# A change to a kernel

A Trainium2 kernel in Tile for eight cores. Each change is traced through the code before it is run; then its result is given, and at the end why.

## The inputs

From the reference program:

~~~python
kernel_name = 'mk_macaron_d1_jaxref_r8_df00b2'
~~~

The reference program's inputs, by name, type and shape, before any split over the cores:

~~~text
L0_attn_x: bfloat16 [4, 512, 128]
L0_attn_Wq: bfloat16 [128, 128]
L0_attn_Wk: bfloat16 [128, 128]
L0_attn_Wv: bfloat16 [128, 128]
L0_ffn_ln1_g: bfloat16 [128]
L0_ffn_ln1_b: bfloat16 [128]
L0_ffn_ln2_g: bfloat16 [128]
L0_ffn_ln2_b: bfloat16 [128]
L0_ffn_wq: bfloat16 [128, 128]
L0_ffn_bq: bfloat16 [128]
L0_ffn_wk: bfloat16 [128, 128]
L0_ffn_bk: bfloat16 [128]
L0_ffn_wv: bfloat16 [128, 128]
L0_ffn_bv: bfloat16 [128]
L0_ffn_wo: bfloat16 [128, 128]
L0_ffn_bo: bfloat16 [128]
L0_ffn_gate_w: bfloat16 [128, 8]
L0_ffn_gate_b: bfloat16 [8]
L0_ffn_w1: bfloat16 [8, 128, 512]
L0_ffn_b1: bfloat16 [8, 512]
L0_ffn_w2: bfloat16 [8, 512, 128]
L0_ffn_b2: bfloat16 [8, 128]
~~~

## The kernel

This version passes the check below.

~~~python
import math
import concourse.bass as bass
from concourse import mybir
from concourse.libnrt import (
    TRN2_NUM_CORES_PER_NODE as NODE,
    PhysicalAddress,
    get_dma_mask_from_physical,
    logical_to_physical_core_id,
)
from concourse.kernels.custom_comms.operand import DstId, remote_transfer
F32 = mybir.dt.float32
F16 = mybir.dt.float16
BF = mybir.dt.bfloat16
I32 = mybir.dt.int32
U32 = mybir.dt.uint32
A = mybir.ActivationFunctionType
O = mybir.AluOpType
X = mybir.AxisListType.X
EPS = 1e-5
SH = 0.25
NEG = -30000.0
C1 = 35.0
RMAX, RMIN = 1e30, 1e-30
TINY = 1e-37
W2 = 8
ISQ8 = 1.0 / math.sqrt(8.0)
ISQ128 = 1.0 / math.sqrt(128.0)
NE = 8
E = mybir.EngineType
def input_shard_spec():
    return {}
def _arms(tc, engines):
    for arm in tc.SwitchCoreId(engines, n=2 * NODE):
        yield arm, arm.logical % 8
def _send(cc, arm, rank, sem, src, dst, n_eng):
    base = arm.logical - arm.logical % 8
    pd = logical_to_physical_core_id(base + rank, arm.node_id_4, trn_type="TRN2")
    m = get_dma_mask_from_physical(arm.pa.phys, pd)
    es = [e for e in range(16) if m >> e & 1][:n_eng]
    assert len(es) == n_eng
    pa = PhysicalAddress.from_phys(pd)
    cc.remote_dma_fused(
        [
            remote_transfer(
                dst_ids=[DstId(rid=pa.rid, pnc=pa.pnc)],
                dma_engine_mask=sum(1 << e for e in es),
                remote_sem=sem.sem,
                src=src,
                dst=dst,
            )
        ]
    )
QC = [0, 2]
PH = [[0, 1], [2, 3]]
class Kern:
    def __init__(self, tc, ins, out, cp, wp, ps_s, ps_m, ps_v):
        self.tc, self.nc, self.ins, self.out = tc, tc.nc, ins, out
        self.cp, self.wp, self.ps_s, self.ps_m, self.ps_v = cp, wp, ps_s, ps_m, ps_v
    def mps(self, shape, dt=F32):
        return self.ps_m.tile(shape, dt, tag="m", name="m")
    def load(self):
        nc, tc, cp, ins = self.nc, self.tc, self.cp, self.ins
        p = lambda n: ins["L0_ffn_" + n]
        w = {n: cp.tile([128, 128], BF, name=n) for n in ("wk", "wq", "wv", "wo", "Wq", "Wk", "Wv")}
        self.w = w
        self.vb = cp.tile([128, 8], BF, name="vb")
        self.gw = cp.tile([128, 8], BF, name="gw")
        self.row = cp.tile([1, 128 + 8], BF, name="row")
        o = 0
        self.b1b = [cp.tile([128, 2048], BF, name=f"b1b{i}") for i in range(2)]
        self.b2n = cp.tile([8, 128], BF, name="b2n")
        self.bor, o = self.row[:, o : o + 128], o + 128
        self.gbr = self.row[:, o : o + 8]
        self.w1 = [cp.tile([128, 4, 512], BF, name=f"w1{i}") for i in range(2)]
        self.w2 = cp.tile([128, 8, 4, 128], BF, name="w2")
        one = lambda ap: ap.rearrange("(o n) -> o n", o=1)
        col = lambda eng, i, n: eng.dma_start(out=self.vb[:, i : i + 1], in_=p(n)[:].rearrange("(p o) -> p o", o=1))
        xd = ins["L0_attn_x"]
        S, G = nc.sync, nc.gpsimd
        col(G, 2, "ln2_g")
        col(G, 3, "ln2_b")
        for arm, r in _arms(tc, [mybir.EngineType.SP]):
            h = r & 1
            for i, b in enumerate((h, 1 - h, 2 + h, 3 - h)):
                S.dma_start(out=self.xb[i][:], in_=xd[r // 2, b * 128 : b * 128 + 128, :])
                if i == 0:
                    col(S, 0, "ln1_g")
                    col(S, 1, "ln1_b")
                    col(S, 4, "bq")
                    S.dma_start(out=w["wk"][:], in_=p("wk")[:, :])
                    S.dma_start(out=w["wq"][:], in_=p("wq")[:, :])
        S.dma_start(out=w["wv"][:], in_=p("wv")[:, :])
        for i in range(2):
            S.dma_start(out=self.w1[i][:], in_=p("w1")[4 * i : 4 * i + 4, :, :].rearrange("e h f -> h e f"))
            S.dma_start(out=self.b1b[i][:], in_=one(p("b1")[4 * i : 4 * i + 4, :].flatten()).to_broadcast([128, 2048]))
        S.dma_start(out=w["wo"][:], in_=p("wo")[:, :])
        col(S, 5, "bv")
        S.dma_start(out=self.bor, in_=one(p("bo")[:]))
        S.dma_start(out=self.gw[:], in_=p("gate_w")[:, :])
        S.dma_start(out=self.gbr, in_=one(p("gate_b")[:]))
        S.dma_start(out=self.w2[:], in_=p("w2")[:, :, :].rearrange("e (p c) h -> p e c h", c=4))
        S.dma_start(out=self.b2n[:], in_=p("b2")[:, :])
        for n in ("Wq", "Wk", "Wv"):
            S.dma_start(out=w[n][:], in_=ins["L0_attn_" + n][:, :])
    def consts(self):
        nc, tc, cp = self.nc, self.tc, self.cp
        G, V = nc.gpsimd, nc.vector
        nc.scalar.preload_act_table_set("natural_log_exp_and_others")
        mk = cp.tile([128, 4, 4], F16, name="mk")
        G.memset(mk[:], 1.0)
        G.affine_select(out=mk[:], in_=mk[:], compare_op=O.is_ge, fill=0.0, base=0, pattern=[[-8, 4], [-32, 4]], channel_multiplier=1)
        G.affine_select(out=mk[:], in_=mk[:], compare_op=O.is_ge, fill=0.0, base=7, pattern=[[8, 4], [32, 4]], channel_multiplier=-1)
        self.ident = cp.tile([128, 128], F16, name="ident")
        G.memset(self.ident[:], 1.0)
        G.affine_select(out=self.ident[:], in_=self.ident[:], compare_op=O.is_equal, fill=0.0, base=0, pattern=[[-1, 128]], channel_multiplier=1)
        self.warm = cp.tile([128, 512], F16, name="warm")
        V.memset(self.warm[:], 0.0)
        self.eps = cp.tile([128, 2], F32, name="epst")
        V.memset(self.eps[:, 0:1], EPS)
        V.memset(self.eps[:, 1:2], EPS * EPS)
        self.mc1 = cp.tile([128, 1], F32, name="mc1")
        V.memset(self.mc1[:], -C1)
        self.mh2 = cp.tile([128, 4], F32, name="mh2")
        V.memset(self.mh2[:], -0.5)
        self.one1 = cp.tile([1, 128], F16, name="one1")
        V.memset(self.one1[:], 1.0)
        self.onesh = cp.tile([1, 128], F16, name="onesh")
        V.memset(self.onesh[:], 1.0 / (128.0 * SH))
        self.R = cp.tile([128, 68], F32, name="R")
        V.memset(self.R[:], 1.0)
        self.vaug = [[cp.tile([128, 8, 2, 9], F16, name=f"vaug{f}{c}") for c in range(4)] for f in range(2)]
        self.vaug2 = [cp.tile([128, 129], F16, name=f"vaug2{c}") for c in range(4)]
        for c in range(4):
            V.memset(self.vaug[0][c][:], 1.0)
        self.vec = cp.tile([128, 6], F32, name="vec")
        self.g1, self.b1, self.g2, self.b2, self.bq, self.bv = (self.vec[:, i : i + 1] for i in range(6))
        self.M = cp.tile([128, 16, 128], F16, name="M")
        self.mk = mk
    def masks(self, gs):
        for g in gs:
            self.nc.vector.tensor_copy(self.M[:, 4 * g : 4 * g + 4, :], self.mk[:, :, g].unsqueeze(2).to_broadcast([128, 4, 128]))
    def consts1(self):
        G = self.nc.gpsimd
        self.nc.vector.tensor_copy(self.vec[:, 0:2], self.vb[:, 0:2])
        G.tensor_copy(self.vec[:, 4:5], self.vb[:, 4:5])
    def consts2(self):
        nc, tc, cp = self.nc, self.tc, self.cp
        G, V = nc.gpsimd, nc.vector
        G.tensor_copy(self.vec[:, 2:4], self.vb[:, 2:4])
        self.identb = cp.tile([128, 128], BF, name="identb")
        G.tensor_copy(self.identb[:], self.ident[:])
        self.iot = cp.tile([128, 8], F32, name="iot")
        G.iota(self.iot[:], pattern=[[1, 8]], base=0, channel_multiplier=0, allow_small_or_imprecise_dtypes=True)
        self.mask0 = cp.tile([128, 2, 2, 128], F16, name="mask0")
        G.memset(self.mask0[:], 0.0)
        for i in range(2):
            G.affine_select(out=self.mask0[:, i, i, :], in_=self.mask0[:, i, i, :], compare_op=O.is_ge, fill=NEG, base=0, pattern=[[1, 128]], channel_multiplier=-1)
        for arm, r in _arms(tc, [mybir.EngineType.Pool]):
            h = r & 1
            G.memset(self.mask0[:, 0, 1, :], NEG if h else 0.0)
            G.memset(self.mask0[:, 1, 0, :], 0.0 if h else NEG)
        for c in range(4):
            G.memset(self.vaug2[c][:], 1.0)
            G.memset(self.vaug[1][c][:], 1.0)
    def fill(self, t, rhs, k):
        for _ in range(k if t else 0):
            self.nc.tensor.matmul(t[:, 0, 0:128], lhsT=self.warm[:, 0:128], rhs=rhs, start=True, stop=True)
    def warm_up(self, k):
        for i in range(k):
            n = 2 if i == k - 1 or not i else 1
            self.nc.tensor.matmul(self.V[:, 0:n, :], lhsT=self.warm[:, 0:128], rhs=self.warm[:, 0 : n * 160], start=True, stop=True, skip_group_check=True)
    def prep_attn2(self):
        nc, cp = self.nc, self.cp
        t = self.mps([128, 2, 128], BF)
        nc.tensor.transpose(t[:, 0, :], self.w["Wq"][:], self.identb[:])
        nc.tensor.transpose(t[:, 1, :], self.w["Wk"][:], self.identb[:])
        wt = cp.tile([128, 2, 128], BF, name="wqkT")
        nc.vector.tensor_copy(wt[:], t[:])
        a = self.mps([128, 128])
        nc.tensor.matmul(a[:], lhsT=wt[:, 0, :], rhs=wt[:, 1, :], start=True, stop=True)
        self.A2 = cp.tile([128, 128], F16, name="A2")
        nc.vector.tensor_scalar(self.A2[:], a[:], ISQ128, None, op0=O.mult)
    def prep_out(self):
        nc, cp = self.nc, self.cp
        b = self.mps([1, 128])
        nc.tensor.matmul(b[:], lhsT=self.vb[:, 5:6], rhs=self.w["wo"][:], start=True, stop=False)
        nc.tensor.matmul(b[:], lhsT=self.one1[:, 0:1], rhs=self.bor, start=False, stop=True)
        self.bo2 = cp.tile([1, 128], F16, name="bo2")
        nc.vector.tensor_copy(self.bo2[:], b[:])
    def prep_moe(self):
        nc, cp = self.nc, self.cp
        d = cp.tile([128, 1], F32, name="dcol")
        nc.gpsimd.tensor_scalar(d[:], self.b2, 1.0 / SH, None, op0=O.mult)
        nc.gpsimd.tensor_tensor(d[:], d[:], self.g2, op=O.subtract)
        nc.gpsimd.tensor_scalar(d[:], d[:], 1.0 / 128.0, None, op0=O.mult)
        D = cp.tile([128, 128], F16, name="Dm")
        nc.gpsimd.tensor_scalar(D[:], self.ident[:], self.g2, d[:], op0=O.mult, op1=O.add)
        self.W1 = [cp.tile([128, 512], F16, name=f"W1s{e}") for e in range(8)]
        self.GW = cp.tile([128, 8], F16, name="GWs")
        for e in range(8):
            c = self.mps([128, 512])
            nc.tensor.matmul(c[:], lhsT=D[:], rhs=self.w1[e // 4][:, e % 4, :], start=True, stop=True)
            nc.vector.scalar_tensor_tensor(self.W1[e][:], self.b1b[e // 4][:, e % 4 * 512 : e % 4 * 512 + 512], 1.0 / (128.0 * SH), c[:], op0=O.mult, op1=O.add)
            yield
        g = self.mps([128, 8])
        nc.tensor.matmul(g[:], lhsT=D[:], rhs=self.gw[:], start=True, stop=False)
        nc.tensor.matmul(g[:], lhsT=self.onesh[:], rhs=self.gbr, start=False, stop=True)
        nc.vector.tensor_copy(self.GW[:], g[:])
        self.prep_attn2()
        self.prep_out()
        yield
    def stats(self, mv, src, n=128):
        nc = self.nc
        st = self.wp.tile([128, 6], F32, tag="st", name="st", bufs=6)
        nc.vector.bn_stats(st[0:n], src)
        nc.vector.bn_aggr(mv, st[0:n])
    def rstd(self, out, var, n=128, k=1, double=False, act=True):
        nc = self.nc
        l = self.wp.tile([128, 4], F32, tag="ln", name="ln", bufs=8)[0:n, 0:k]
        if act:
            bias = self.eps[0:n, 1:2] if double else self.eps[0:n, 0:1]
            nc.scalar.activation(l, var, A.Ln, scale=1.0 + EPS if double else 1.0, bias=bias)
            nc.scalar.activation(out, l, A.Exp, scale=-0.5)
        else:
            if double:
                nc.vector.tensor_scalar(l, var, 1.0 + EPS, EPS * EPS, op0=O.mult, op1=O.add)
            else:
                nc.vector.tensor_scalar(l, var, EPS, None, op0=O.add)
            nc.gpsimd.tensor_tensor(out, l, self.mh2[0:n, 0:k], op=O.pow)
    def new_ffn(self, f, xs, qc, tag=""):
        cp = self.cp
        s = type("S", (), {})()
        s.f, s.xs, s.qc = f, xs, qc
        s.kT = [cp.tile([128, 128], F16, name=f"kT{tag}{f}{c}") for c in range(4)]
        s.Q = [cp.tile([128, 16, 128], F16, name=f"Q{tag}{f}{t}") for t in range(len(qc))]
        s.h0 = [cp.tile([128, 128], F32, name=f"h0{tag}{f}{t}") for t in range(len(qc))]
        s.tag = tag
        s.started = [False] * 2
        s.st, s.sums = {}, {}
        return s
    def front_mv(self, s, cs):
        k = len(cs)
        mv = self.cp.tile([128, k, 2], F32, name=f"mvf{s.tag}{s.f}{cs[0]}")
        r = self.cp.tile([128, k], F32, name=f"rf{s.tag}{s.f}{cs[0]}")
        r0 = self.cp.tile([128, k], F32, name=f"r0f{s.tag}{s.f}{cs[0]}")
        for i, c in enumerate(cs):
            self.stats(mv[:, i, :], s.xs[c])
            s.st[c] = (mv[:, i, 0:1], r[:, i : i + 1], r0[:, i : i + 1])
        s.sums[cs[0]] = mv, r, r0
    def front_rstd(self, s, cs, act):
        k = len(cs)
        mv, r, r0 = s.sums[cs[0]]
        self.rstd(r[:], mv[:, :, 1], k=k, double=True, act=act)
        self.rstd(r0[:], mv[:, :, 1], k=k, act=act)
    def front_stats(self, s, cs, act):
        self.front_mv(s, cs)
        self.front_rstd(s, cs, act)
    def front(self, s, c, act, between=None):
        nc, wp = self.nc, self.wp
        x = s.xs[c]
        mu, r1, r0 = s.st[c]
        xn = wp.tile([128, 128], F16, tag="xnf", name="xnf", bufs=4)
        nc.vector.tensor_scalar(xn[:], x, mu, r1, op0=O.subtract, op1=O.mult)
        tp = self.mps([128, 128], F16)
        nc.tensor.transpose(tp[:], xn[:], self.ident[:])
        if between:
            between()
        hnT = wp.tile([128, 128], F16, tag="hnT", name="hnT", bufs=3)
        if act:
            nc.scalar.activation(hnT[:], tp[:], A.Identity, scale=self.g1, bias=self.b1)
        else:
            nc.vector.tensor_scalar(hnT[:], tp[:], self.g1, self.b1, op0=O.mult, op1=O.add)
        qt = s.qc.index(c) if c in s.qc else None
        n = 128 if qt is not None else 0
        kq = self.mps([128, 2, 128])
        if n:
            nc.tensor.matmul(kq[:, 0, 0:n], lhsT=self.w["wq"][:], rhs=hnT[:, 0:n], start=True, stop=True)
        nc.tensor.matmul(kq[:, 1, :], lhsT=self.w["wk"][:], rhs=hnT[:], start=True, stop=True)
        if between:
            self.warm_up(W2)
        if n:
            qb = wp.tile([128, 128], F16, tag="qb", name="qb")
            nc.vector.tensor_scalar(qb[:], kq[:, 0, 0:n], self.bq, ISQ8, op0=O.add, op1=O.mult)
        def heads(gs):
            for g in gs:
                hs = slice(4 * g, 4 * g + 4)
                eng = nc.vector if qt == 0 or s.tag else nc.gpsimd
                eng.tensor_tensor(s.Q[qt][:, hs, :], qb[:].unsqueeze(1).to_broadcast([128, 4, n]), self.M[:, hs, :], op=O.mult)
        if act:
            nc.scalar.copy(s.kT[c][:], kq[:, 1, :])
        else:
            nc.vector.tensor_copy(s.kT[c][:], kq[:, 1, :])
        if n:
            heads((0, 1))
        v = self.mps([128, 128])
        nc.tensor.matmul(v[:], lhsT=hnT[:], rhs=self.w["wv"][:], start=True, stop=True)
        nc.vector.tensor_copy(self.vaug[s.f][c][:, :, :, 0:8], v[:].rearrange("p (a h d) -> p a h d", h=2, d=8))
        if n:
            heads((2, 3))
        if n:
            nc.gpsimd.tensor_scalar(s.h0[qt][:], x[0:n], mu[0:n], r0[0:n], op0=O.subtract, op1=O.mult)
    def exp_step(self, s, qt, c, gp):
        nc, wp = self.nc, self.wp
        pv = self.pv[qt]
        if not s.started[qt]:
            s.started[qt] = True
            nc.vector.memset(self.V[:, qt, :], TINY)
        S = self.ps_s.tile([128, 2, 512], F32, tag="S", name="S")
        for gg in range(2):
            h = 4 * (2 * gp + gg)
            nc.tensor.matmul(S[:, gg, :], lhsT=s.kT[c][:], rhs=s.Q[qt][:, h : h + 4, :].rearrange("p j q -> p (j q)"), start=True, stop=True)
        P = wp.tile([128, 8, 128], BF, tag="P", name="P", bufs=6)
        nc.scalar.activation(P[:].rearrange("p h q -> p (h q)"), S[:].rearrange("p g q -> p (g q)"), A.Exp, bias=self.mc1[:])
        va = self.vaug[s.f][c][:].rearrange("p a h e -> p a (h e)")
        for i in range(8):
            pr, hp = 4 * gp + i // 2, i % 2
            nc.tensor.matmul(pv[:, pr, 9 * hp : 9 * hp + 9], lhsT=P[:, i, :], rhs=va[:, pr, 8 * hp : 8 * hp + 9], start=False, stop=False, skip_group_check=True)
    def steps(self, s, qt, cs):
        for c in cs:
            for gp in (0, 1):
                self.exp_step(s, qt, c, gp)
                yield
    def tail(self, s, qt, dst, act, on_act, wide=False, hook=None):
        nc, wp = self.nc, self.wp
        pv = self.pv[qt % 2]
        c0 = s.f * 32 + qt % 2 * 16
        rec = self.R[:, c0 : c0 + 16].rearrange("p (a h) -> p a h", h=2)
        nc.vector.reciprocal(rec, pv[:, :, 8:10])
        on = wp.tile([128, 8, 2, 8], F16, tag="on", name="on")
        nc.vector.tensor_tensor(on[:], pv.rearrange("p a (h e) -> p a h e", h=2)[:, :, :, 0:8], rec.unsqueeze(3).to_broadcast([128, 8, 2, 8]), op=O.mult)
        dm = self.ps_s.tile([128, 2, 512], F32, tag="S", name="S") if wide else None
        self.fill(dm, on[:].rearrange("p a h d -> p (a h d)"), 5)
        pr = self.mps([128, 128])
        nc.tensor.matmul(pr[:], lhsT=self.one1[:], rhs=self.bo2[:], start=True, stop=False)
        tp = self.mps([128, 128], F16)
        nc.tensor.transpose(tp[:], on[:].rearrange("p a h d -> p (a h d)"), self.ident[:])
        oT = wp.tile([128, 128], F16, tag="oT", name="oT")
        nc.vector.tensor_copy(oT[:], tp[:])
        nc.tensor.matmul(pr[:], lhsT=oT[:], rhs=self.w["wo"][:], start=False, stop=True)
        self.fill(dm, oT[:], 20)
        xff = wp.tile([128, 128], F32, tag="xff", name="xff")
        nc.vector.tensor_tensor(xff[:], pr[:], s.h0[qt][:], op=O.add)
        if hook:
            hook[0]()
        yield
        mv = wp.tile([128, 2], F32, tag="mv2", name="mv2")
        self.stats(mv[:], xff[:])
        r2 = wp.tile([128, 1], F32, tag="r2", name="r2")
        self.rstd(r2[:], mv[:, 1:2], act=act)
        xn2 = wp.tile([128, 128], F16, tag="xn2", name="xn2")
        nc.vector.tensor_scalar(xn2[:], xff[:], mv[:, 0:1], r2[:], op0=O.subtract, op1=O.mult)
        tp2 = self.mps([128, 128], F16)
        nc.tensor.transpose(tp2[:], xn2[:], self.ident[:])
        self.fill(dm, xn2[:], 4)
        xsT = wp.tile([128, 128], F16, tag="xsT", name="xsT")
        nc.vector.tensor_scalar(xsT[:], tp2[:], SH, None, op0=O.add)
        yield
        if wide:
            base = self.base(s, qt, xff)
            with self.tc.manual_schedule(engines={E.PE, E.DVE, E.Activation, E.Pool}):
                self.moe_wide(base, xsT, dst, hook and hook[1])
            yield
            return
        mids = {}
        def mid(e):
            mids[e] = self.mps([128, 4, 128])
            self.mid(mids[e][:], e, xsT)
        lg = self.gate(xsT)
        mid(0)
        g = self.onehot(lg)
        acc = self.base(s, qt, xff)[:]
        yield
        for e in range(8):
            mr = self.relu(mids[e][:], e in on_act)
            if e < 7:
                mid(e + 1)
            acc = self.combine(e, self.down(e, mr), g, acc, dst)
            if e == 0:
                mhT = self.mhT(g)
            if e == 2:
                acc = self.add_b2(mhT, acc)
            yield
    def mid(self, m, e, xsT):
        for c in range(4):
            self.nc.tensor.matmul(m[:, c, :], lhsT=self.W1[e][:, c::4], rhs=xsT[:], start=True, stop=True)
    def gate(self, xsT):
        lg = self.mps([128, 8])
        self.nc.tensor.matmul(lg[:], lhsT=xsT[:], rhs=self.GW[:], start=True, stop=True)
        return lg
    def onehot(self, lg):
        nc, wp = self.nc, self.wp
        lgs = wp.tile([128, 8], F32, tag="lgs", name="lgs")
        nc.vector.tensor_copy(lgs[:], lg[:])
        mx = wp.tile([128, 8], F32, tag="mx", name="mx")
        nc.vector.max(mx[:], lgs[:])
        ix = wp.tile([128, 8], U32, tag="ix", name="ix")
        nc.vector.max_index(ix[:], mx[:], lgs[:])
        ixf = wp.tile([128, 1], F32, tag="ixf", name="ixf")
        nc.gpsimd.tensor_copy(ixf[:], ix[:, 0:1])
        mh = wp.tile([128, 8], F32, tag="mh", name="mh")
        nc.gpsimd.tensor_scalar(mh[:], self.iot[:], ixf[:], 0.5, op0=O.is_equal, op1=O.mult)
        mh16 = wp.tile([128, 8], F16, tag="mh16", name="mh16")
        nc.gpsimd.tensor_copy(mh16[:], mh[:])
        return mh, mh16
    def base(self, s, qt, xff):
        base = self.wp.tile([128, 128], F32, tag="base", name="base")
        self.nc.vector.scalar_tensor_tensor(base[:], xff[:], 0.5, s.xs[s.qc[qt]], op0=O.mult, op1=O.add)
        return base
    def relu(self, m, on_act):
        mr = self.wp.tile([128, 4, 128], F16, tag="mr", name="mr", bufs=6)
        if on_act:
            self.nc.scalar.activation(mr[:], m, A.Relu)
        else:
            self.nc.vector.tensor_scalar(mr[:], m, 0.0, None, op0=O.max)
        return mr
    def down(self, e, mr):
        y = self.mps([128, 128])
        for c in range(4):
            self.nc.tensor.matmul(y[:], lhsT=mr[:, c, :], rhs=self.w2[:, e, c, :], start=(c == 0), stop=(c == 3))
        return y
    def combine(self, e, y, g, acc, dst):
        nxt = dst if e == 7 else self.wp.tile([128, 128], F32, tag="acc", name="acc", bufs=4)[:]
        self.nc.vector.scalar_tensor_tensor(nxt, y[:], g[0][:, e : e + 1], acc, op0=O.mult, op1=O.add)
        return nxt
    def mhT(self, g):
        mt = self.mps([8, 128], F16)
        self.nc.tensor.transpose(mt[:], g[1][:], self.ident[:])
        mhT = self.wp.tile([8, 128], F16, tag="mhT", name="mhT")
        self.nc.vector.tensor_copy(mhT[:], mt[:])
        return mhT
    def add_b2(self, mhT, acc):
        bs = self.mps([128, 128])
        self.nc.tensor.matmul(bs[:], lhsT=mhT[:], rhs=self.b2n[:], start=True, stop=True)
        a2 = self.wp.tile([128, 128], F32, tag="acc", name="acc", bufs=4)
        self.nc.vector.tensor_tensor(a2[:], bs[:], acc, op=O.add)
        return a2[:]
    def moe_wide(self, base, xsT, dst, hook):
        mids = {}
        def mid2(e):
            m = self.ps_s.tile([128, 2, 4, 128], F32, tag="S", name="S")
            for i in range(2):
                mids[e + i] = m[:, i]
                self.mid(m[:, i], e + i, xsT)
        lg = self.gate(xsT)
        mid2(0)
        mid2(2)
        g = self.onehot(lg)
        if hook:
            hook()
        mr = {}
        r = lambda e, a: mr.update({e: self.relu(mids[e], a)})
        r(0, True)
        r(1, False)
        r(2, True)
        y0 = self.down(0, mr[0])
        mid2(4)
        r(3, False)
        y1 = self.down(1, mr[1])
        acc = self.combine(0, y0, g, base[:], dst)
        r(4, True)
        y2 = self.down(2, mr[2])
        acc = self.combine(1, y1, g, acc, dst)
        mhT = self.mhT(g)
        mid2(6)
        r(5, False)
        y3 = self.down(3, mr[3])
        acc = self.combine(2, y2, g, acc, dst)
        r(6, True)
        y4 = self.down(4, mr[4])
        acc = self.combine(3, y3, g, acc, dst)
        r(7, True)
        y5 = self.down(5, mr[5])
        acc = self.combine(4, y4, g, acc, dst)
        acc = self.add_b2(mhT, acc)
        y6 = self.down(6, mr[6])
        acc = self.combine(5, y5, g, acc, dst)
        y7 = self.down(7, mr[7])
        acc = self.combine(6, y6, g, acc, dst)
        self.combine(7, y7, g, acc, dst)
    def attn2_x(self, c, act):
        nc, wp = self.nc, self.wp
        x = self.x1[c][:]
        mv = wp.tile([128, 2], F32, tag="mvf", name="mvf", bufs=4)
        r = wp.tile([128, 1], F32, tag="r1f", name="r1f", bufs=4)
        self.stats(mv[:], x)
        self.rstd(r[:], mv[:, 1:2], act=act)
        xn = wp.tile([128, 128], F16, tag="xnf", name="xnf", bufs=4)
        nc.vector.tensor_scalar(xn[:], x, mv[:, 0:1], r[:], op0=O.subtract, op1=O.mult)
        tp = self.mps([128, 128], F16)
        nc.tensor.transpose(tp[:], xn[:], self.ident[:])
        nc.vector.tensor_copy(self.xT[c][:], tp[:])
    def attn2(self, ph, act):
        nc, wp = self.nc, self.wp
        x1 = self.x1
        cs = PH[ph]
        for c in cs:
            self.attn2_x(c, act)
            yield
        nq = 128 * len(cs)
        GT = wp.tile([128, 256], F16, tag="GT", name="GT")
        for i, c in enumerate(cs):
            g = self.mps([128, 128])
            nc.tensor.matmul(g[:], lhsT=self.A2[:], rhs=self.xT[c][:], start=True, stop=True)
            nc.vector.tensor_copy(GT[:, i * 128 : i * 128 + 128], g[:])
        ks = list(range(cs[-1] + 1))
        P = wp.tile([128, 4, 256], BF, tag="P2", name="P2")
        Ss = []
        for kp in (cs,) if ph == 0 else (PH[0], cs):
            S = self.mps([128, 2, 256])
            Ss.append((kp, S))
            diag = kp is cs
            if diag:
                nc.tensor.matmul(S[:].rearrange("p a b -> p (a b)"), lhsT=self.ident[:], rhs=self.mask0[:].rearrange("p a b q -> p (a b q)"), start=True, stop=False, skip_group_check=True)
            for i, k in enumerate(kp):
                nc.tensor.matmul(S[:, i, :], lhsT=self.xT[k][:], rhs=GT[:], start=not diag, stop=True, skip_group_check=True)
        for c in cs:
            v = self.mps([128, 128])
            nc.tensor.matmul(v[:], lhsT=self.xT[c][:], rhs=self.w["Wv"][:], start=True, stop=True)
            nc.vector.tensor_copy(self.vaug2[c][:, 0:128], v[:])
        for kp, S in Ss:
            nc.scalar.activation(P[:, kp[0] : kp[0] + 2, :], S[:], A.Exp)
        yield
        for i, c in enumerate(cs):
            o = self.mps([128, 129])
            for k in ks:
                nc.tensor.matmul(o[:], lhsT=P[:, k, i * 128 : i * 128 + 128], rhs=self.vaug2[k][:], start=(k == 0), stop=(k == ks[-1]))
            rec = self.R[:, 64 + c : 65 + c]
            nc.vector.reciprocal(rec, o[:, 128:129])
            nc.vector.scalar_tensor_tensor(self.x2[c][:], o[:, 0:128], rec, x1[c][:], op0=O.mult, op1=O.add)
            yield
    def forward(self):
        nc, tc, cp = self.nc, self.tc, self.cp
        self.x1 = [cp.tile([128, 128], F32, name=f"x1{c}") for c in range(4)]
        self.x2 = [cp.tile([128, 128], F32, name=f"x2{c}") for c in range(4)]
        self.xT = [cp.tile([128, 128], F16, name=f"xT{c}") for c in range(4)]
        res = [cp.tile([128, 128], BF, name=f"res{t}") for t in range(2)]
        allr = [cp.tile([128, 8, 128], BF, name=f"allr{t}") for t in range(2)]
        bad = cp.tile([1, 1], F32, name="bad")
        allf = cp.tile([1, 8], F32, name="allf")
        self.xb = [cp.tile([128, 128], BF, name=f"xb{i}") for i in range(4)]
        x1 = self.x1
        xdst = [x1[1][:], x1[3][:]]
        self.V = self.ps_v.tile([128, 2, 160], F32, name="V")
        self.pv = [self.V[:, i, :].rearrange("p (a e) -> p a e", e=20) for i in range(2)]
        with tc.collective(replica_groups=[list(range(8))], shared_outs=xdst + [a[:] for a in allr] + [allf[:]], sems=5) as cc:
            def send1(qt):
                for arm, r in _arms(tc, [mybir.EngineType.Pool]):
                    _send(cc, arm, r ^ 1, cc.sems[qt], x1[QC[qt]][:], xdst[qt], 16)
            def send_flag():
                hi = cp.tile([128, 68], F32, name="f_hi")
                lo = cp.tile([128, 68], F32, name="f_lo")
                nc.gpsimd.tensor_scalar(hi[:], self.R[:], RMAX, None, op0=O.is_gt)
                nc.gpsimd.tensor_scalar(lo[:], self.R[:], RMIN, None, op0=O.is_lt)
                nc.gpsimd.tensor_tensor(hi[:], hi[:], lo[:], op=O.add)
                nc.vector.tensor_reduce(lo[:, 0:1], hi[:], axis=X, op=O.max)
                nc.gpsimd.tensor_reduce(bad[:], lo[:, 0:1], axis=mybir.AxisListType.XYZWC, op=O.max)
                for arm, r in _arms(tc, [mybir.EngineType.Pool]):
                    _send(cc, arm, 0, cc.sems[4], bad[:], allf[:, r : r + 1], 1)
            flag = cp.tile([1, 1], I32, name="flag")
            self.flag = flag
            def take_flags():
                for arm, r in _arms(tc, [mybir.EngineType.Pool]):
                    if r == 0:
                        cc.wait_inc(cc.sems[4], 8, acquire=[allf[:]])
                        nc.gpsimd.tensor_reduce(flag[:], allf[:], axis=mybir.AxisListType.XYZWC, op=O.max)
                    else:
                        nc.gpsimd.memset(flag[:], 0)
            def send2(qt):
                for arm, r in _arms(tc, [mybir.EngineType.Pool]):
                    _send(cc, arm, 0, cc.sems[2 + qt], res[qt][:], allr[qt][:, r, :], NE)
            xs1 = [t[:] for t in self.xb]
            s1 = self.new_ffn(0, xs1, QC)
            s2 = self.new_ffn(1, [t[:] for t in self.x2], QC)
            def chain1(qt, act, on_act, fact, wide=False):
                while "prep" not in done:
                    yield
                yield from self.tail(s1, qt, x1[QC[qt]][:], act, on_act, wide)
                send1(qt)
                yield
                while qt and f"a{qt - 1}" not in done:
                    yield
                cc.wait_inc(cc.sems[qt], 16, acquire=[xdst[qt]])
                yield from self.attn2(qt, True)
                done.add(f"a{qt}")
                self.front_stats(s2, PH[qt], fact)
                for c in PH[qt]:
                    self.front(s2, c, fact)
                    yield
            def chain2(qt, act, on_act, wide):
                yield from self.tail(s2, qt, res[qt][:], act, on_act, wide, (send_flag, take_flags) if qt else None)
                send2(qt)
                yield
            def chain_prep():
                for c in (2, 3):
                    self.front(s1, c, False)
                    yield
                g = self.prep_moe()
                while next(g, "end") != "end":
                    next(g, "end")
                    yield
            done, live = set(), []
            def start(name, gen):
                live.append((name, gen))
                next(gen)
            def tick():
                for it in list(live):
                    if next(it[1], "end") == "end":
                        live.remove(it)
                        done.add(it[0])
            def exps(s, items):
                for qt, cs, need, after in items:
                    while not all(n in done for n in need):
                        tick()
                    for _ in self.steps(s, qt, cs):
                        tick()
                    for name, g in after:
                        start(name, g())
            def early():
                self.consts1()
                self.masks([2, 3])
                self.warm_up(5)
                self.front_mv(s1, [1, 2, 3])
            with tc.manual_schedule(engines={E.DVE, E.Activation, E.PE, E.Pool, E.SP}):
                self.consts()
                self.load()
                self.warm_up(25)
                self.masks([0])
                self.front_stats(s1, [0], True)
                self.masks([1])
                self.front(s1, 0, True, early)
                self.front_rstd(s1, [1, 2, 3], True)
                self.consts2()
                self.front(s1, 1, False)
            start("prep", chain_prep())
            C = [lambda q=q, a=a: chain1(q, *a) for q, a in enumerate(((False, (1, 3, 5, 7), True), (True, (0, 2, 4, 6), True, True)))]
            D = [lambda q=q, a=a: chain2(q, *a) for q, a in enumerate(((False, (5, 7), False), (True, (0, 2, 4, 6), True)))]
            exps(s1, [(0, [0], [], []), (0, [1, 2, 3], [], [("c0", C[0])]), (1, range(4), [], [("c1", C[1])])])
            exps(s2, [(0, [0, 1], ["c0"], []), (0, [2, 3], ["c1"], [("d0", D[0])]), (1, range(4), [], [("d1", D[1])])])
            while live:
                tick()
            for arm, r in _arms(tc, [mybir.EngineType.Pool, mybir.EngineType.SP]):
                if r == 0:
                    for qt in range(2):
                        n, lo = 128, 256 * qt
                        cc.wait_inc(cc.sems[2 + qt], 8 * NE, acquire=[allr[qt][:]])
                        for h in range(2):
                            nc.sync.dma_start(
                                out=self.out[:, lo + h * n : lo + h * n + n, :].rearrange("b p f -> p b f"),
                                in_=allr[qt][:, h::2, :],
                            )
    def safe_softmax(self, S, nk, m0, P):
        nc, wp = self.nc, self.wp
        m = wp.tile([128, 2], F32, tag="sm", name="sm")
        nc.vector.tensor_reduce(m[:, 0:m0], S, axis=X, op=O.max)
        n = wp.tile([128, 2], F32, tag="sn", name="sn")
        nc.vector.tensor_scalar(n[:, 0:m0], m[:, 0:m0], -1.0, None, op0=O.mult)
        for i in range(m0):
            nc.scalar.activation(P[:, i, :], S[:, i, :], A.Exp, bias=n[:, i : i + 1])
    def safe_T(self, P, nk):
        nc, wp = self.nc, self.wp
        t = self.mps([128, 4, 128], F16)
        for c in range(nk):
            nc.tensor.transpose(t[:, c, :], P[:, c * 128 : c * 128 + 128], self.ident[:])
        T = wp.tile([128, 4, 128], F16, tag="sT", name="sT")
        nc.vector.tensor_copy(T[:, 0:nk, :], t[:, 0:nk, :])
        return T
    def safe_ffn(self, s, dst, after):
        nc, wp = self.nc, self.wp
        self.front_stats(s, [0, 1, 2, 3], True)
        for c in range(4):
            self.front(s, c, False)
        for qt in range(4):
            pv = self.pv[qt % 2]
            nc.vector.memset(self.V[:, qt % 2, :], 0.0)
            for pr in range(8):
                S = self.ps_s.tile([128, 2, 512], F32, tag="S", name="S")
                for hp in range(2):
                    for c in range(4):
                        nc.tensor.matmul(S[:, hp, c * 128 : c * 128 + 128], lhsT=s.Q[qt][:, 2 * pr + hp, :], rhs=s.kT[c][:], start=True, stop=True)
                P = wp.tile([128, 2, 512], F16, tag="sP", name="sP")
                self.safe_softmax(S[:], 512, 2, P)
                for hp in range(2):
                    T = self.safe_T(P[:, hp, :], 4)
                    for c in range(4):
                        va = self.vaug[s.f][c][:].rearrange("p a h e -> p a (h e)")
                        nc.tensor.matmul(pv[:, pr, 9 * hp : 9 * hp + 9], lhsT=T[:, c, :], rhs=va[:, pr, 8 * hp : 8 * hp + 9], start=False, stop=False, skip_group_check=True)
            for _ in self.tail(s, qt, dst(qt), True, ()):
                pass
            after(qt)
    def safe(self):
        nc, tc, cp, wp = self.nc, self.tc, self.cp, self.wp
        rows = [0, 1, 2, 3]
        xd = self.ins["L0_attn_x"]
        v = nc.values_load(self.flag[0:1, 0:1], min_val=0, max_val=2)
        with tc.If(v != 0):
            mask = cp.tile([128, 128], F32, name="smask")
            nc.gpsimd.memset(mask[:], 0.0)
            nc.gpsimd.affine_select(out=mask[:], in_=mask[:], compare_op=O.is_ge, fill=NEG, base=0, pattern=[[-1, 128]], channel_multiplier=1)
            xs = [cp.tile([128, 128], BF, name=f"sx{c}") for c in rows]
            s1 = self.new_ffn(0, [t[:] for t in xs], rows, "s")
            s2 = self.new_ffn(1, [t[:] for t in self.x2], rows, "s")
            with tc.For_i(0, 4, 1) as b:
                for c in rows:
                    nc.sync.dma_start(out=xs[c][:], in_=xd[bass.ds(b, 1), c * 128 : c * 128 + 128, :].rearrange("b p f -> p (b f)"))
                self.safe_ffn(s1, lambda qt: self.x1[qt][:], lambda qt: None)
                for c in rows:
                    self.attn2_x(c, True)
                    t = self.mps([128, 128])
                    nc.tensor.matmul(t[:], lhsT=self.xT[c][:], rhs=self.w["Wv"][:], start=True, stop=True)
                    nc.vector.tensor_copy(self.vaug2[c][:, 0:128], t[:])
                    g = self.mps([128, 128])
                    nc.tensor.matmul(g[:], lhsT=self.A2[:], rhs=self.xT[c][:], start=True, stop=True)
                    GT = wp.tile([128, 128], F16, tag="sG", name="sG")
                    nc.vector.tensor_copy(GT[:], g[:])
                    S = self.ps_s.tile([128, 2, 512], F32, tag="S", name="S")
                    for k in range(c + 1):
                        nc.tensor.matmul(S[:, 0, k * 128 : k * 128 + 128], lhsT=GT[:], rhs=self.xT[k][:], start=True, stop=True)
                    diag = S[:, 0, c * 128 : c * 128 + 128]
                    nc.vector.tensor_tensor(diag, diag, mask[:], op=O.add)
                    nk = 128 * (c + 1)
                    P = wp.tile([128, 2, 512], F16, tag="sP", name="sP")
                    self.safe_softmax(S[:, 0:1, 0:nk], nk, 1, P[:, 0:1, 0:nk])
                    T = self.safe_T(P[:, 0, :], c + 1)
                    o = self.mps([128, 129])
                    for k in range(c + 1):
                        nc.tensor.matmul(o[:], lhsT=T[:, k, :], rhs=self.vaug2[k][:], start=(k == 0), stop=(k == c))
                    rec = wp.tile([128, 1], F32, tag="srec", name="srec")
                    nc.vector.reciprocal(rec[:], o[:, 128:129])
                    nc.vector.scalar_tensor_tensor(self.x2[c][:], o[:, 0:128], rec[:], self.x1[c][:], op0=O.mult, op1=O.add)
                ro = [wp.tile([128, 128], BF, tag="sro", name="sro", bufs=4) for _ in rows]
                self.safe_ffn(
                    s2,
                    lambda qt: ro[qt][:],
                    lambda qt: nc.sync.dma_start(out=self.out[bass.ds(b, 1), qt * 128 : qt * 128 + 128, :].rearrange("b p f -> p (b f)"), in_=ro[qt][:]),
                )
def kernel(tc, ins, outs):
    nc = tc.nc
    PS = bass.MemoryType.PSUM
    with (
        tc.tile_pool(name="cp", bufs=1) as cp,
        tc.tile_pool(name="wp", bufs=2) as wp,
        tc.tile_pool(name="ps_s", bufs=2, space=PS) as ps_s,
        tc.tile_pool(name="ps_m", bufs=3, space=PS) as ps_m,
        tc.tile_pool(name="ps_v", bufs=1, space=PS) as ps_v,
    ):
        k = Kern(tc, ins, outs[0], cp, wp, ps_s, ps_m, ps_v)
        k.forward()
        k.safe()
~~~

## The check

Each version is built for the chip and then run in the instruction-level simulator with its race detector on. The run must end, and the outputs must be finite and agree with the reference within bounds. A version can fail by a data race, a semaphore race, a deadlock, NaN or inf, wrong values, a read of memory that it has not written, or a refusal by the build. The simulator fills memory that was never written with NaN and refuses most reads of bytes that still belong to an earlier tile. Tile gives a tile its slot at its first write; tiles of one tag take their slots in the order in which the code first writes them, while other ready work may be reordered; a deadlock over slots is found when the kernel is built. The race detector takes semaphore waits and drains, with what follows from them, as order. Queue order serves between TensorE's matmuls and transposes, except in the row-tile case below; on another engine it does not order a compute instruction's write after an earlier compute instruction's read, whatever the distance. It also counts as data races, when nothing orders them, two engines on one PSUM bank and 32-partition quadrant, reads included; two matmuls from different row tiles of one tiling mode into one bank and quadrant; and two Pool instructions in which different Q7 cores both read or both write the same 16 partitions, the cores being counted from each operand's start partition. A wait on an engine's compute instruction covers its earlier compute instructions. Most reads of SBUF or PSUM bytes last written under another tensor's name are refused, padding included.

## Change 1, to the kernel above

~~~diff
--- before.py
+++ after.py
@@ -450,28 +450,28 @@
         mr = {}
         r = lambda e, a: mr.update({e: self.relu(mids[e], a)})
         r(0, True)
-        r(1, False)
-        r(2, True)
+        r(2, False)
         y0 = self.down(0, mr[0])
-        mid2(4)
+        r(1, True)
         r(3, False)
         y1 = self.down(1, mr[1])
+        mid2(4)
+        y2 = self.down(2, mr[2])
         acc = self.combine(0, y0, g, base[:], dst)
-        r(4, True)
-        y2 = self.down(2, mr[2])
         acc = self.combine(1, y1, g, acc, dst)
         mhT = self.mhT(g)
         mid2(6)
-        r(5, False)
+        r(4, True)
         y3 = self.down(3, mr[3])
         acc = self.combine(2, y2, g, acc, dst)
-        r(6, True)
+        r(5, True)
         y4 = self.down(4, mr[4])
         acc = self.combine(3, y3, g, acc, dst)
-        r(7, True)
+        acc = self.add_b2(mhT, acc)
+        r(6, True)
         y5 = self.down(5, mr[5])
         acc = self.combine(4, y4, g, acc, dst)
-        acc = self.add_b2(mhT, acc)
+        r(7, True)
         y6 = self.down(6, mr[6])
         acc = self.combine(5, y5, g, acc, dst)
         y7 = self.down(7, mr[7])
~~~

### Trace

1. The diff touches only `moe_wide`.
 - `r(1, False); r(2, True)` becomes `r(2, False)`: relu of expert 2 moves to DVE; tag `mr` (6 slots), S tile of `mid2(2)`.
 - `mid2(4)` before `r(3)` is replaced there by `r(1, True)`: relu 1 goes to ScalarE.
 - `mid2(4)` and `y2` now come after `y1` and before combine 0; tags `S` (2 slots) and `m` (3 slots).
 - `r(4, True)` moves below `mid2(6)`; `r(5)` goes to ScalarE.
 - `add_b2` moves from after combine 4 to after combine 3; `r(6)` and `r(7)` each move later. Tags `m`, `acc` (4 slots).

2. Per-engine order is kept by `manual_schedule`. After `gate`, `mid2(0)`, `mid2(2)`:
 - PE: y0, y1, mid2(4), y2, mhT transpose, mid2(6), y3, y4, bs, y5, y6, y7.
 - ScalarE: r0, r1, r4, r5, r6, r7.
 - DVE: onehot part, r2, r3, c0, c1, mhT copy, c2, c3, add_b2, c4, c5, c6, c7.
 All eight relus are present, each ahead of its `down` in the code: r2 and r3 precede y2 and y3, r4 precedes y4, r7 precedes y7. Every `mr[e]` lookup finds a key.

3. Tag `S`: does `mid2(4)` wait on something behind it? `dm` has its last use at `self.fill(dm, xn2[:], 4)`, earlier on PE, so `mid2(0)` and `mid2(2)` obtain both slots. `mid2(4)` takes the slot of experts 0 and 1, freed by r0 and r1. Both are on ScalarE and read only `mid2(0)`; y1 ahead on PE already waits for r1. `mid2(6)` takes the slot of experts 2 and 3, freed by r2 and r3, early on DVE. No cycle here.

4. Tag `m`: y0, y1 and y2 are now all written before combine 0 in the code, three of three slots. `lg` is released by the `lgs` copy on DVE, ahead of r2, so a third slot comes free. Could another chain hold a slot? The narrow tail keeps `mids[e + 1]` across a yield, and its relu would come after this block. Suppose one slot is held that way: y2 then waits for y0's release, made by `combine(0, y0, ...)`. That instruction needs y0, `g` and `base`, and sits on DVE behind only r2 and r3. None needs y2, so it closes even in that case.

5. The later `m` tiles, with three free: mt takes y0's slot after c0; y3 takes y1's after c1; y4 takes y2's after c2 or mt's after the mhT copy. bs follows once c2 or that copy has run. y5 can take y3's after c3, y6 bs's or y4's after add_b2 or c4, y7 the next after that. Each freeing DVE instruction uses a product already written by PE: c3 uses y3, ahead of bs; add_b2 uses bs, ahead of y5. With one slot fewer, does y4 before c3 hang? mt frees by its copy, then y3 and y4 take the two slots; bs needs c3, which needs only y3. It runs.

6. Tag `mr`: first-write order is 0, 2, 1, 3, 4, 5, 6, 7. The first six fill six slots. r6 can take mr0's, freed by y0; r7 can take mr1's, freed by y1. Both are far ahead on PE. Tag `acc`: each tile has one reader, the next link, so four slots suffice.

7. Values: the sum is base, e0 to e3, b2, e4 to e7. Does `add_b2` see its operand? `mhT` is copied after c1, before bs. The output still goes to `dst` at e equal to 7. fp32 reordering of one addend is negligible. Relu is the same function on either engine; the Trainium skill's ScalarE page lists relu among functions in every set, so no table switch is needed.

8. Banks: each S tile is [128,2,512] fp32, two banks, one expert per bank. ScalarE reads the banks of tile 0/1 and DVE those of 2/3, so two readers of one tile no longer even overlap. For experts 4 to 7 ScalarE alone reads. Against PE writes, Tile's dependencies generate the waits. The Trainium skill's PSUM page counts any two engines in one bank and quadrant as a collision; y tiles are each padded to a bank of their own.

9. The hook: `take_flags` waits on Pool after `mh` and `mh16` have been queued there, and no moved line adds Pool work. c0 therefore does not depend on that wait.

10. The riskiest new access is y2's first write with y0 and y1 live; c0, which does not depend on y2, closes it. No fault found; the forecast is a pass.

Verdict before the run: it passes the check (chance of passing: 92 in 100).

### Result

The version passed the check.

## Why change 1 passed

A near version deadlocked:

~~~text
concourse.bass_interp.DeadlockException: Deadlock detected!
Tile m_3758 (needed by I-3759, InstMatmult from kernel.py::427) is waiting for a slot of tag 'm' (without tag= or offset=, a tile's tag is its name) of pool 'ps_m' (bufs=3); all of that tag's slots are held by m_3730, m_3739, m_3753.
If the tiles on a line above must be live at the same time, raise bufs= for their tag or give some of them another tag.
Core 0, ins I-3761, InstTensorCopy from kernel.py::429 deadlocked waiting for instruction I-3759, InstMatmult from kernel.py::427 to complete in instruction I-3761
[cut]
~~~

From that version to this one:

~~~diff
--- before.py
+++ after.py
@@ -458,7 +458,7 @@
         mid2(4)
         y2 = self.down(2, mr[2])
-        mhT = self.mhT(g)
         acc = self.combine(0, y0, g, base[:], dst)
         acc = self.combine(1, y1, g, acc, dst)
+        mhT = self.mhT(g)
         mid2(6)
         r(4, True)
~~~

The easiest place to break is tag `m` with `bufs=3`. In `moe_wide`, `y0`, `y1` and `y2` are all written before any `combine`, so they can hold all three slots. The next `m` tile is `mt`, written by the transpose in `mhT`.

Under `manual_schedule` TensorE and VectorE keep the code's order. In the near version `mhT = self.mhT(g)` stood before `combine(0, y0, ...)`. The transpose then needs a slot that only a `combine` frees, while the copy into `mhT` stands ahead of that `combine` on VectorE and waits for the transpose.

The message agrees: m_3758 waits with m_3730, m_3739 and m_3753 holding every slot, and the InstTensorCopy I-3761 waits for the InstMatmult I-3759. The first diff's hunk header puts `mr = {}` at line 450, so counting back makes line 427 the transpose in `mhT` and line 429 its copy. The gaps between the numbers 3730, 3739, 3753 and 3758 match the tiles and instructions that the code creates from `y0` through `y1` and `y2` to `mt`, which makes the holders `y0`, `y1` and `y2`.

Here `mhT` follows combines 0 and 1. Those read `y0` and `y1`, already issued on TensorE, and need no new `m` slot, so two slots are free for `mt` and then `y3`. The deciding rule, that a tile waits at its first write, when all of its tag's slots are held, until an earlier tile of its tag is released, comes from the check's text and the message.

On a chip. No chip run of this version is shown, and a pass in the simulator leaves that open.

The trace in hindsight. The forecast was right. Step 5 decided it: "mt takes y0's slot after c0", resting on the VectorE order of step 2, in which c0 and c1 precede the `mhT` copy. Step 4 supplied the other half, that `y0`, `y1` and `y2` fill "three of three slots". The pass settles the slot doubts of steps 3 to 6 as far as this schedule goes; it does not show that the case with one slot fewer arose. Step 9 holds because the Pool `tensor_reduce` that reads `allf` comes after the `onehot` work; the `cc.wait_inc` itself executes nothing.

To carry over. When a hand-ordered block moves matmul products ahead of the instructions that release them, count the live tiles of the PSUM tag at each new first write. Then check that the releasing instruction is not queued behind a reader of the tile that is still waiting for a slot.
